# Rebalancing work between engines: last tile's transpose evacuation, the final group's block sums, and the down-weight sign schedule

A Trainium2 kernel in raw Bass, reviewed for correctness before it was run.

## The reference

~~~python
import numpy as np
import jax
import jax.numpy as jnp
def _softmax(x, axis=-1):
    return jax.nn.softmax(x, axis=axis)
def _gelu(x):
    return jax.nn.gelu(x, approximate=True)
def _silu(x):
    return jax.nn.silu(x)
def _sigmoid(x):
    return jax.nn.sigmoid(x)
def _layernorm(x, axis=-1, eps=1e-05):
    m = jnp.mean(x, axis=axis, keepdims=True)
    v = jnp.var(x, axis=axis, keepdims=True)
    return (x - m) / jnp.sqrt(v + eps)
def _scatter_add(tgt, idx, src, axis=0):
    return tgt.at[idx].add(src)
def _segment_sum(src, seg, n):
    return jax.ops.segment_sum(src, seg, n)
kernel_name = 'mk_seq_preln_d1_jaxref_r4_8b9ab8'
def setup_inputs(seed: int=0):
    np.random.seed(seed)
    _w = jnp.asarray
    def _L0_attn_setup():
        import jax, jax.numpy as jnp
        import numpy as np
        B, T, D = (8, 1024, 512)
        K, V = (64, 128)
        def _gated_delta(x, Wq, Wk, Wv, Wo, Wb, bb, Wd, bd):
            q = jnp.einsum('btd,dk->btk', x, Wq)
            k = jnp.einsum('btd,dk->btk', x, Wk)
            v = jnp.einsum('btd,dv->btv', x, Wv)
            beta = jax.nn.sigmoid(jnp.einsum('btd,dk->btk', x, Wb) + bb)
            delta = jax.nn.softplus(jnp.einsum('btd,dk->btk', x, Wd) + bd)
            def step(S, inp):
                qt, kt, vt, bt, dt = inp
                kv = jnp.einsum('bk,bv->bkv', kt, vt)
                S = bt[:, :, None] * S + dt[:, :, None] * kv
                ot = jnp.einsum('bk,bkv->bv', qt, S)
                return (S, ot)
            S0 = jnp.zeros((x.shape[0], Wq.shape[1], Wv.shape[1]), dtype=x.dtype)
            xs = tuple((jnp.swapaxes(a, 0, 1) for a in (q, k, v, beta, delta)))
            _, outs = jax.lax.scan(step, S0, xs)
            out = jnp.swapaxes(outs, 0, 1)
            return jnp.einsum('btv,vd->btd', out, Wo)
        key = jax.random.key(seed)
        ks = jax.random.split(key, 9)
        s_d = 1.0 / np.sqrt(D)
        s_v = 1.0 / np.sqrt(V)
        return {'x': jax.random.normal(ks[0], (B, T, D), dtype=jnp.float32), 'Wq': jax.random.uniform(ks[1], (D, K), jnp.float32, -s_d, s_d), 'Wk': jax.random.uniform(ks[2], (D, K), jnp.float32, -s_d, s_d), 'Wv': jax.random.uniform(ks[3], (D, V), jnp.float32, -s_d, s_d), 'Wo': jax.random.uniform(ks[4], (V, D), jnp.float32, -s_v, s_v), 'Wb': jax.random.uniform(ks[5], (D, K), jnp.float32, -s_d, s_d), 'bb': jax.random.uniform(ks[6], (K,), jnp.float32, -s_d, s_d), 'Wd': jax.random.uniform(ks[7], (D, K), jnp.float32, -s_d, s_d), 'bd': jax.random.uniform(ks[8], (K,), jnp.float32, -s_d, s_d)}
    _L0_attn_in = _L0_attn_setup()
    def _L0_ffn_setup():
        import jax, jax.numpy as jnp
        import numpy as np
        EPS = 1e-08
        def _quantize(w):
            gamma = jnp.mean(jnp.abs(w))
            return jnp.clip(jnp.round(w / (gamma + EPS)), -1.0, 1.0)
        def _bitlinear(x, w):
            return jnp.matmul(x, _quantize(w).T)
        key = jax.random.key(seed)
        k1, k2, k3, k4 = jax.random.split(key, 4)
        d, h = (512, 1408)
        x = jax.random.normal(k1, (4, 512, d), dtype=jnp.float32)
        w1 = jax.random.normal(k2, (h, d), dtype=jnp.float32)
        w2 = jax.random.normal(k3, (h, d), dtype=jnp.float32)
        w3 = jax.random.normal(k4, (d, h), dtype=jnp.float32)
        return {'x': x, 'w1': w1, 'w2': w2, 'w3': w3}
    _L0_ffn_in = _L0_ffn_setup()
    _d = {'L0_attn_x': _L0_attn_in['x'], 'L0_attn_Wq': _L0_attn_in['Wq'], 'L0_attn_Wk': _L0_attn_in['Wk'], 'L0_attn_Wv': _L0_attn_in['Wv'], 'L0_attn_Wo': _L0_attn_in['Wo'], 'L0_attn_Wb': _L0_attn_in['Wb'], 'L0_attn_bb': _L0_attn_in['bb'], 'L0_attn_Wd': _L0_attn_in['Wd'], 'L0_attn_bd': _L0_attn_in['bd'], 'L0_ffn_w1': _L0_ffn_in['w1'], 'L0_ffn_w2': _L0_ffn_in['w2'], 'L0_ffn_w3': _L0_ffn_in['w3']}
    _x0 = _d['L0_attn_x']
    _d['L0_attn_x'] = jax.random.normal(jax.random.fold_in(jax.random.key(seed), 1), (2, 1024, 512), dtype=_x0.dtype)
    del _x0
    return _d
def reference(L0_attn_x, L0_attn_Wq, L0_attn_Wk, L0_attn_Wv, L0_attn_Wo, L0_attn_Wb, L0_attn_bb, L0_attn_Wd, L0_attn_bd, L0_ffn_w1, L0_ffn_w2, L0_ffn_w3):
    def _L0_attn_ref(x, Wq, Wk, Wv, Wo, Wb, bb, Wd, bd):
        import jax, jax.numpy as jnp
        import numpy as np
        B, T, D = (8, 1024, 512)
        K, V = (64, 128)
        def _gated_delta(x, Wq, Wk, Wv, Wo, Wb, bb, Wd, bd):
            q = jnp.einsum('btd,dk->btk', x, Wq)
            k = jnp.einsum('btd,dk->btk', x, Wk)
            v = jnp.einsum('btd,dv->btv', x, Wv)
            beta = jax.nn.sigmoid(jnp.einsum('btd,dk->btk', x, Wb) + bb)
            delta = jax.nn.softplus(jnp.einsum('btd,dk->btk', x, Wd) + bd)
            def step(S, inp):
                qt, kt, vt, bt, dt = inp
                kv = jnp.einsum('bk,bv->bkv', kt, vt)
                S = bt[:, :, None] * S + dt[:, :, None] * kv
                ot = jnp.einsum('bk,bkv->bv', qt, S)
                return (S, ot)
            S0 = jnp.zeros((x.shape[0], Wq.shape[1], Wv.shape[1]), dtype=x.dtype)
            xs = tuple((jnp.swapaxes(a, 0, 1) for a in (q, k, v, beta, delta)))
            _, outs = jax.lax.scan(step, S0, xs)
            out = jnp.swapaxes(outs, 0, 1)
            return jnp.einsum('btv,vd->btd', out, Wo)
        return _gated_delta(x, Wq, Wk, Wv, Wo, Wb, bb, Wd, bd)
    def _L0_ffn_ref(x, w1, w2, w3):
        import jax, jax.numpy as jnp
        import numpy as np
        EPS = 1e-08
        def _quantize(w):
            gamma = jnp.mean(jnp.abs(w))
            return jnp.clip(jnp.round(w / (gamma + EPS)), -1.0, 1.0)
        def _bitlinear(x, w):
            return jnp.matmul(x, _quantize(w).T)
        x1 = _bitlinear(x, w1)
        x2 = _bitlinear(x, w2)
        hidden = jax.nn.sigmoid(x1) * x2
        return _bitlinear(hidden, w3)
    x = L0_attn_x
    x = x + _L0_attn_ref(_layernorm(x, axis=-1), L0_attn_Wq, L0_attn_Wk, L0_attn_Wv, L0_attn_Wo, L0_attn_Wb, L0_attn_bb, L0_attn_Wd, L0_attn_bd)
    x = x + _L0_ffn_ref(_layernorm(x, axis=-1), L0_ffn_w1, L0_ffn_w2, L0_ffn_w3)
    return x
_drawn_inputs = setup_inputs
def setup_inputs(seed=0):
    import zlib
    import numpy as np
    out = dict(_drawn_inputs(seed))
    spreads = {}
    factors = {'L0_attn_bb': 4.417, 'L0_attn_bd': 3.057}
    for name, (base, spread) in spreads.items():
        noise = np.random.default_rng([zlib.crc32(name.encode()), seed]).standard_normal(out[name].shape)
        drawn = base * np.exp(spread * noise) if base else spread * noise
        out[name] = jnp.asarray(drawn.astype(out[name].dtype))
    for name, factor in factors.items():
        out[name] = (out[name] * factor).astype(out[name].dtype)
    return out
~~~

## The kernel before

This version passed the check below.

Parts that the change does not touch are left out, as marked.

~~~python
import concourse.bass as bass
from concourse import mybir
from contextlib import ExitStack
class Steps:
    def __init__(self):
        self.n = 0
    def next(self):
        self.n += 1
        return self.n
def build_gated_delta_ternary_ffn(nc, x, Wq, Wk, Wv, Wo, Wb, bb, Wd, bd, w1, w2, w3, out):
    f32, f16, u32 = mybir.dt.float32, mybir.dt.float16, mybir.dt.uint32
    ALU, ACT, AX = mybir.AluOpType, mybir.ActivationFunctionType, mybir.AxisListType
    B, T, D = x.shape
    K, V, H = Wq.shape[1], Wv.shape[1], w1.shape[0]
    P = 128
    C = T // P
    DT, HT = D // P, H // P
    G = C // 2
    NL = 7
    FRONT = C
    QUICK = (0, 1, 3)
    GATED = 4
    LN_EPS, Q_EPS = 1e-5, 1e-8
    WN = HT * D
    QU = 4
    SL = WN // QU
    XS, XS_FAST = 2048.0, 512.0
    FAST = (1, 2, 3)
    HP = 2 * P
    HS, HS_LAST = 64.0, 16.0
    JD = (HT - 1) // 2
    ROUND = 1.5 * 2.0 ** 23
    QS = 3
# ... lines 34 to 39 left out
    with ctx:
        def sb(name, shape, dt=f32):
            return ctx.enter_context(nc.sbuf_tensor(name, shape, dt))
        def pb(name, dt=f32, n=512):
            return ctx.enter_context(nc.psum_tensor(name, [P, n], dt))
        def sem(name):
            return ctx.enter_context(nc.semaphore(name))
        x_sb = sb("x_sb", [P, B, C, D])
        XT = DT * 512
# ... lines 49 to 56 left out
        X = sb("X", [P, NL, 2 * P])
# ... lines 58 to 85 left out
        GT = sb("GT", [P, P])
        own = sb("own", [P, 2, P])
        S = sb("S", [P, V])
        oT = sb("oT", [P, B, P])
        hid = w_nat[:, 0:WN].bitcast(f16).rearrange("p (j s n) -> p s j n", s=2, j=HT)
        T_END = XT + 3 * H + 3 * HP
        XS_AT = {1: (T_END + 8 * P, T_END + 8 * P + XT), 2: (0, T_END + 8 * P + XT + 6 * HP),
# ... lines 93 to 137 left out
        steps_done = sem("steps_done")
        tile_T = sem("tile_T")
        xnT0_ready, xnT1_ready = sem("xnT0_ready"), sem("xnT1_ready")
        proj_done, v_done, v_stored = sem("proj_done"), sem("v_done"), sem("v_stored")
        z_copied, z_ready, beta_ready, u_ready = (sem("z_copied"), sem("z_ready"), sem("beta_ready"),
                                                  sem("u_ready"))
        stored = sem("stored")
        abs_done, abs_summed, sums_spread = sem("abs_done"), sem("abs_summed"), sem("sums_spread")
        ABS = (slice(0, 2), slice(2, 3))
        ABS_ACT, ABS_ACT_DONE = (3, 4, 2, 5, 6, 7, 8, 9), (6, 8)
# ... lines 148 to 159 left out
        gate_done, up_done = sem("gate_done"), sem("up_done")
        sig_ready, hid_ready, hi_ready, lo_ready = (sem("sig_ready"), sem("hid_ready"), sem("hi_ready"),
                                                    sem("lo_ready"))
        sums_ready, T_ready = sem("sums_ready"), sem("T_ready")
        m1_done, m2_done, m3_done, m4_done, m5_done, m6_done, m7_done = (sem(f"m{n}_done") for n in range(1, 8))
        seeded, u2_ready, u3_ready = sem("seeded"), sem("u2_ready"), sem("u3_ready")
        sig_a_ready, sig_b_ready, up_a_ready, up_b_ready = (sem("sig_a_ready"), sem("sig_b_ready"),
                                                            sem("up_a_ready"), sem("up_b_ready"))
        pool_hid = sem("pool_hid")
        d1_ready, d3_ready, d24_ready, dT_ready = sem("d1_ready"), sem("d3_ready"), sem("d24_ready"), sem("dT_ready")
        dhi_ready, dlo_ready = sem("dhi_ready"), sem("dlo_ready")
        dx_done, dy_done, dv_done, dz_done = sem("dx_done"), sem("dy_done"), sem("dv_done"), sem("dz_done")
        x_read, z_read = sem("x_read"), sem("z_read")
        down_done, y_ready, y_stored = sem("down_done"), sem("y_ready"), sem("y_stored")
        def steady(c):
            return c - len([q for q in QUICK if q < c])
        def kept(c, a, b):
            return store[:, c, a * P:b * P]
        def FG(c, l):
# ... lines 179 to 206 left out
        def scratch(c):
            return (scratch_front if c < GATED else scratch_late)[c % 2]
        def turned(c):
            return xnT[:, c % 2, :, :, :]
        def t_bank(c, b):
            return bank[b]
        def z_bank(c):
# ... lines 214 to 218 left out
        UNITS = HT + DT
        PE_AFTER = {"levels": (2, 7), "o": (4, 9), "wo": (5, 10)}
        DVE_AFTER = {"chain0": (0, 5), "chain1": (0, 5), "masks": (2, 7), "state": (4, 9),
                     "resid": (5, 11), "norm2": (5, 11), "apply": (6, 12), "xlo": (7, 12)}
        ACT_AFTER = {"gt": (2, 7), "oT": (4, 9), "xhi": (7, 12)}
        POOL_AFTER = {"fetch": (0, 3), "norm2": (6, 11), "xlo": (7, 12)}
        SP_AFTER = {"turn": (7, 12)}
        DOWN = 2 * HT
        DVE_NEXT_FAST = {"chain0": (0, 5), "chain1": (0, 5), "masks": (2, 7), "state": (4, 9), "resid": (5, 11),
                         "norm2": (6, 11), "apply": (7, 12), "sums": (None, 12), "xlo": (9, 12), "xloS": (None, 12)}
        ACT_NEXT_FAST = {"gt": (2, 7), "oT": (4, 9), "xhiN": (8, 12), "xhiS": (9, 12)}
        POOL_NEXT_FAST = {"fetch": (0, 3), "norm2": (6, 11), "sums0": (7, None), "sums1": (7, None), "xlo": (7, None)}
        SP_NEXT_FAST = {"turn": (10, 12)}
        PE_FAST = {"levels": (0, 5), "o": (1, 8), "wo": (2, 9)}
        DVE_FAST = {"chain0": (-2, None), "chain1": (-2, None),
# ... lines 234 to 238 left out
        ACT_FAST = {"gt": (0, 6), "oT": (2, 9), "xhiN": (HT, HT + 2), "xhiS": (HT + 1, HT + 2)}
        POOL_FAST = {"fetch": (-1, 0), "sums0": (10, None), "sums1": (11, None), "norm2": (9, HT + 1)}
        SP_FAST = {"turn": (HT, HT + 1)}
# ... lines 242 to 248 left out
                            at.setdefault(key, []).append((s, 2 * g + 2 + k))
            return at
        PE_AT = placed(PE_AFTER, PE_AFTER, PE_FAST)
        DVE_AT = placed(DVE_AFTER, DVE_NEXT_FAST, DVE_FAST)
        ACT_AT = placed(ACT_AFTER, ACT_NEXT_FAST, ACT_FAST)
        POOL_AT = placed(POOL_AFTER, POOL_NEXT_FAST, POOL_FAST)
        SP_AT = placed(SP_AFTER, SP_NEXT_FAST, SP_FAST)
        W12_FRONT = 3
        W12_AT = {0: (3, 4), 1: (5, 6), 2: (7, 8), 3: (9, 10)}
        W3_AT = {4: (0, 1), 5: (2, 3), 6: (4,), 7: (5, 6), 8: (7, 8), 9: (9, 10)}
        R12_AT = {0: (7,), 1: (8,)}
        R12_POOL, R3_POOL = (9, 10), range(2 * DT)
        EXPS_AT = {11: (4,), 12: (5,), 13: (6,)}
        T_AT = {4: (3,), 6: (2,), 8: (4,), HT + 2: (1,)}
        GATES_AT = {12: (5,), 13: (6,)}
        R3_CUT = (0, 5 * P, H)
        def tile(c, b):
            return x_sb[:, b, c, :]
        def xT(g):
# ... lines 268 to 300 left out
        keep_at = ([xs[:, b, :, :].rearrange("p s d -> p (s d)").bitcast(f32) for b in range(B)]
                   + [w_nat[:, WN + at:WN + at + 512] for at in (XS_AT[2][1] + 640, XS_AT[2][1] + 640 + 512, T_END)])
        dsum = [f[:, 0:JD * HP].rearrange("p (j n) -> p j n", j=JD)
                for f in (x_all[:, :, :, :].rearrange("p a b d -> p (a b d)"),
                          x_all[:, :, :, :].rearrange("p a b d -> p (a b d)")[:, JD * HP:2 * JD * HP],
                          X[:, :, :].rearrange("p l n -> p (l n)"),
                          w_proj[:, :, :, :].rearrange("p a t n -> p (a t n)"))]
        dsplit = store[:, :, :].rearrange("p c n -> p (c n)").bitcast(f16)[:, 0:8 * JD * HP].rearrange(
            "p (n s j m) -> p n s j m", n=4, s=2, j=JD)
        DT1, DT2, DT3, DT4 = (w_nat[:, WN + at:WN + at + JD * P].bitcast(f16).rearrange("p (j n) -> p j n", j=JD)
                              for at in (0, JD * P, 2 * JD * P, XS_AT[2][1]))
        d_left, d_right = slice(0, HP), slice(HP, D)
        d_rows, d_rest = slice(0, JD), slice(JD, 2 * JD)
        def hid_f32(g, u):
            return keep_at[u] if g == G - 1 and u < JD else hid32[:, u % 2, :]
        def d_bank(name, t):
# ... lines 317 to 324 left out
        def hid_at(g, part, j, m):
            at = (m % 2 * 2 + m // 2 if g in FAST else m) * P
            return hid[:, part, j, at:at + P]
        def tiles(ap):
            return ap.rearrange("p (t n) -> p t n", t=DT)
        carried = Steps()
# ... lines 331 to 335 left out
        def _(sp_):
# ... lines 337 to 368 left out
            def turn_x(c):
# ... lines 370 to 378 left out
                for b in range(B):
                    sp_.wait_ge((xlo0_ready, xlo1_ready)[b], c + 1)
                    sp_.dma_start_transpose(xT_tile(c, b), halves(c)[:, b, :, :].rearrange("p s n -> p (s n)")
                                            ).then_inc(xT_in, 16)
            def store_half(b, cols, tiles):
                sp_.dma_start(out_v[:, b, tiles, cols], x_sb[:, b, tiles, cols]).then_inc(y_stored, 16)
            def store_blocks(g):
                sp_.wait_ge(y_ready, g * DT + 1)
# ... lines 387 to 429 left out
        def _(pool):
# ... lines 431 to 500 left out
            def round3(k):
                t, h = k % DT, k // DT
                at = nat[2][:, t * H + R3_CUT[h]:t * H + R3_CUT[h + 1]]
                nc.gpsimd.tensor_scalar(at, at, inv[:, 2:3], ROUND, ALU.mult, ALU.add).then_inc(pool_rounded3, 1)
            def norm2(c):
                pool.wait_ge(stats2_ready, c + 1)
# ... lines 507 to 533 left out
            def sums0(c):
                pool.wait_ge(xn2_ready, B * c + 2)
                pool.wait_ge(xhi_ready, B * c)
                pool.wait_ge(xlo0_ready, c)
                pool.wait_ge(tile_T, 2 * C)
                nc.gpsimd.tensor_tensor(xsum[:, 2, :], A11(0), A11(1), ALU.subtract)
                link(nc.gpsimd.tensor_tensor(xsum[:, 0, :], A11(1), A12(1), ALU.add))
            def sums1(c):
                link(nc.gpsimd.tensor_tensor(xsum[:, 1, :], xsum[:, 0, :], A11(0), ALU.subtract))
                nc.gpsimd.tensor_tensor(xsum[:, 3, :], A12(0), xsum[:, 1, :], ALU.subtract).then_inc(sums_ready, 1)
            def hidden_b(g, u):
                n = fast_n(g, u)
                pool.wait_ge(hi_ready, g * HT + u - 1)
                pool.wait_ge(lo_ready, g * HT + u - 1)
                pool.wait_ge(sig_b_ready, n + 1)
                pool.wait_ge(up_b_ready, n + 1)
                nc.gpsimd.tensor_tensor(hid_f32(g, u)[:, HP:2 * HP], sig[:, u % 2, HP:2 * HP], up[:, u % 2, HP:2 * HP],
                                        ALU.mult).then_inc(pool_hid, 1)
            def hidden_a(g, u):
                n = fast_n(g, u)
                pool.wait_ge(sig_a_ready, n + 1)
                pool.wait_ge(up_a_ready, n + 1)
                if g == G - 1 and u > JD + 1:
                    pool.wait_ge(d24_ready, u - JD - 1)
                nc.gpsimd.tensor_tensor(hid_f32(g, u)[:, 0:HP], sig[:, u % 2, 0:HP], up[:, u % 2, 0:HP],
                                        ALU.mult).then_inc(pool_hid, 1)
                if g == G - 1 and u < JD:
                    pool.wait_ge(pool_hid, 2 * n + 2)
                    nc.gpsimd.tensor_tensor(dsum[2][:, u, :], hid_f32(g, u)[:, 0:HP], hid_f32(g, u)[:, HP:2 * HP],
                                            ALU.subtract).then_inc(d3_ready, 1)
                if g == G - 1 and JD <= u < 2 * JD:
                    pool.wait_ge(pool_hid, 2 * n + 2)
                    nc.gpsimd.tensor_tensor(dsum[0][:, u - JD, :], hid_f32(g, u - JD)[:, HP:2 * HP],
                                            hid_f32(g, u)[:, HP:2 * HP], ALU.add).then_inc(d1_ready, 1)
            make_masks(range(3, NL))
            make_masks(range(0, 3))
            norm(2)
            gates(0)
            fetch(0)
            gates(1)
            norm(4)
            fetch(1)
            norm(5)
# ... lines 577 to 584 left out
            for u in range(UNITS):
                for s, c in POOL_AT.get((0, u), ()):
                    if s != "fetch" or c == 3:
                        attn(s, c)
# ... lines 589 to 599 left out
            for g in FAST:
                for k in range(HT + 2):
                    if k > 1:
                        hidden_a(g, k - 2)
                    for s, c in POOL_AT.get((g, k), ()):
                        if (s, c) != ("fetch", 5):
                            attn(s, c)
                    if 1 <= k <= HT:
                        hidden_b(g, k - 1)
                for s, c in POOL_AT.get((g, UNITS - 1), ()):
                    attn(s, c)
                if g == 1:
                    gates(7)
        @block.scalar
        def _(act):
# ... lines 615 to 619 left out
                nc.scalar.dma_start(bias[half(b), 0:1], bb.rearrange("(k o) -> k o", o=1)).then_inc(bias_in, 16)
                nc.scalar.dma_start(bias[half(b), 1:2], bd.rearrange("(k o) -> k o", o=1)).then_inc(bias_in, 16)
            nc.scalar.preload_act_table_set("natural_log_exp_and_others")
            def evacuate_T(c):
                act.wait_ge(tile_T, 2 * c + 1)
                if c > 1:
                    act.wait_ge(v_done, c - 1)
                nc.scalar.activation(turned(c)[:, :, 0, :], tiles(t_bank(c, 0)[:, :]), ACT.Copy
                                     ).then_inc(xnT0_ready, 1)
                if c == C - 1:
                    return
                act.wait_ge(tile_T, 2 * c + 2)
                nc.scalar.activation(turned(c)[:, :, 1, :], tiles(t_bank(c, 1)[:, :]), ACT.Copy
                                     ).then_inc(xnT1_ready, 1)
            def guess(c):
                for b in range(B):
                    root = rs0[:, c, b:b + 1]
                    act.wait_ge(var_ready, B * QUICK.index(c) + b + 1)
                    link(nc.scalar.activation(root, mv[:, c, b, 1:2], ACT.Ln, bias=rconst[:, 0, 0:1]))
                    nc.scalar.activation(root, root, ACT.Exp, scale=-0.5).then_inc(guess_ready, 1)
# ... lines 640 to 644 left out
            def vcopy(c):
                act.wait_ge(v_done, c + 1)
                nc.scalar.activation(kept(c, 4, 6), pd[:, 0:B * V], ACT.Copy).then_inc(v_stored, 1)
            def apply(c):
                act.wait_ge(rstd_ready, steady(c) + 1)
                if c > 1:
                    act.wait_ge(tile_T, 2 * c - 3)
                nc.scalar.activation(xn[:, c % 2, 0, :], tile(c, 0), ACT.Identity, scale=rs[:, c, 0:1],
                                     bias=shift[:, c:c + 1]).then_inc(xn0_ready, 1)
# ... lines 654 to 669 left out
            def absum(i):
# ... lines 671 to 673 left out
                if k > 1:
                    act.wait_ge(abs_done, k - 1)
                nc.scalar.activation(abs_out[k % 2], tiles(nat[n][:, q * SL:(q + 1) * SL]), ACT.Abs,
                                     accum_out=abs_part[:, n, q:q + 1]).then_inc(abs_done, 1)
            def sign12(j):
# ... lines 679 to 697 left out
            def attn(s, c):
# ... lines 699 to 722 left out
                if s == "xhi":
                    if c > 1:
                        act.wait_ge(xT_in, tokens_in(c - 2))
                    if c == 1:
                        act.wait_ge(tile_T, 2 * 7)
                    if c == 3:
                        for n in range(QS):
# ... lines 730 to 735 left out
            guess(0)
            evacuate_T(0)
            guess(1)
            zcopy(0)
            evacuate_T(1)
            act.wait_ge(bias_in, 64)
            link(nc.scalar.activation(bias[:, 0:1], bias[:, 0:1], ACT.Copy, scale=-1.0))
# ... lines 743 to 746 left out
            zcopy(1)
            evacuate_T(2)
            exps(1)
            vcopy(1)
            zcopy(2)
            evacuate_T(3)
            exps(2)
            vcopy(2)
# ... lines 755 to 759 left out
            attn("oT", 0)
            evacuate_T(4)
            exps(3)
            absum(2)
# ... lines 764 to 769 left out
            attn("oT", 1)
            evacuate_T(5)
            absum(7)
            vcopy(4)
            absum(8)
            apply(6)
            zcopy(5)
            evacuate_T(6)
            attn("xhi", 0)
            vcopy(5)
            guess2(1)
            apply(7)
            sign12(0)
            zcopy(6)
            attn("xhi", 1)
            evacuate_T(7)
            sign12(1)
            vcopy(6)
            zcopy(7)
            vcopy(7)
            absum(9)
            sign12(2)
            def group(g):
                for u in range(UNITS):
                    if u < HT:
                        act.wait_ge(gate_done, g * HT + u + 1)
                        if g * HT + u > 1:
                            act.wait_ge(hid_ready, g * HT + u - 1)
                        nc.scalar.activation(sig[:, u % 2, :], bank[2 * u % 3][:, :], ACT.Sigmoid,
                                             scale=1.0 / XS).then_inc(sig_ready, 1)
                    if 1 <= u <= HT:
                        act.wait_ge(hid_ready, g * HT + u)
                        if u == 1 and g > 0:
                            act.wait_ge(down_done, g * DT)
                        nc.scalar.activation(hid[:, 0, u - 1, :], hid32[:, (u - 1) % 2, :],
                                             ACT.Copy).then_inc(hi_ready, 1)
                    for s, c in ACT_AT.get((g, u), ()):
                        attn(s, c)
                    if g == 0:
                        for j in W12_AT.get(u, ()):
                            sign12(j)
                        for j in W3_AT.get(u, ()):
                            sign3(j)
                    if u == 11:
                        nc.scalar.preload_act_table_set("natural_log_exp_and_others")
                    for c in EXPS_AT.get(u, ()):
                        exps(c)
                    if u == 13:
                        nc.scalar.preload_act_table_set("sigmoid_and_others")
            def seed(g, u):
                n = fast_n(g, u)
                act.wait_ge(m1_done, n + 1)
                if u > 1:
# ... lines 823 to 840 left out
            def sigmoid_a(g, u):
                n = fast_n(g, u)
                act.wait_ge(m2_done, n + 1)
                if n > 1:
                    act.wait_ge(pool_hid, 2 * (n - 1))
                nc.scalar.activation(sig[:, u % 2, 0:HP], bank_c(u)[:, 0:HP], ACT.Sigmoid,
                                     scale=1.0 / XS_FAST).then_inc(sig_a_ready, 1)
            def sigmoid_b(g, u):
                n = fast_n(g, u)
                act.wait_ge(m4_done, n + 1)
                if n > 1:
                    act.wait_ge(pool_hid, 2 * (n - 2) + 1)
                nc.scalar.activation(sig[:, u % 2, HP:2 * HP], bank_a(u)[:, 0:HP], ACT.Sigmoid,
                                     scale=1.0 / XS_FAST).then_inc(sig_b_ready, 1)
            def hidden_hi(g, u):
                act.wait_ge(pool_hid, 2 * (fast_n(g, u) + 1))
                if u == 0:
                    act.wait_ge(down_done, g * DT)
                nc.scalar.activation(hid[:, 0, u, :], hid_f32(g, u), ACT.Copy).then_inc(hi_ready, 1)
            def down_hi_early():
                act.wait_ge(d24_ready, JD)
                nc.scalar.activation(dsplit[:, 1, 0, :, :], dsum[1], ACT.Copy).then_inc(dhi_ready, 1)
                act.wait_ge(d1_ready, JD)
                nc.scalar.activation(dsplit[:, 0, 0, :, :], dsum[0], ACT.Copy).then_inc(dhi_ready, 1)
            def down_hi_late():
                act.wait_ge(d3_ready, JD)
                nc.scalar.activation(dsplit[:, 2, 0, :, :], dsum[2], ACT.Copy).then_inc(dhi_ready, 1)
                nc.scalar.activation(dsplit[:, 3, 0, :, :], dsum[3], ACT.Copy).then_inc(dhi_ready, 1)
            def fast_group(g):
                for k in range(HT + 1):
                    if k > 0:
                        keep_u3(g, k - 1)
# ... lines 873 to 876 left out
                    if k == 0:
                        keep_u2(g, k)
                    for s, c in ACT_AT.get((g, k), ()):
                        attn(s, c)
                    if 0 < k < HT:
# ... lines 882 to 892 left out
                for u in range(HT + 1, UNITS):
                    for s, c in ACT_AT.get((g, u), ()):
                        attn(s, c)
                    if (g, u) == (1, HT + 1):
# ... lines 897 to 906 left out
        def _(dve):
# ... lines 908 to 920 left out
            def quick_norm2(c):
                dve.wait_ge(guess2_ready, 1)
                link(nc.vector.scalar_tensor_tensor(rs1[:, C + c, 0, :], mv2[:, c, :, 1], LN_EPS, rs0[:, C + c, :],
                                                    ALU.add, ALU.mult))
                link(nc.vector.scalar_tensor_tensor(rs1[:, C + c, 1, :], rs1[:, C + c, 0, :], -0.5 * XS,
                                                    rs0[:, C + c, :], ALU.mult, ALU.mult))
                nc.vector.scalar_tensor_tensor(rs2[:, c, :], rs1[:, C + c, 1, :], 1.5 * XS, rs0[:, C + c, :],
                                               ALU.add, ALU.mult).then_inc(rstd2_ready, 1)
            def quick_stats(c):
                for b in range(B):
# ... lines 931 to 935 left out
            def quick_apply(c):
                for b in range(B):
                    guess, scaled, root = rs0[:, c, b:b + 1], rs1[:, c, 0, b:b + 1], rs1[:, c, 1, b:b + 1]
                    dve.wait_ge(guess_ready, B * QUICK.index(c) + b + 1)
                    link(nc.vector.scalar_tensor_tensor(scaled, mv[:, c, b, 1:2], LN_EPS, guess, ALU.add, ALU.mult))
                    link(nc.vector.scalar_tensor_tensor(root, scaled, -0.5, guess, ALU.mult, ALU.mult))
                    link(nc.vector.scalar_tensor_tensor(rs[:, c, b:b + 1], root, 1.5, guess, ALU.add, ALU.mult))
                    if c > 1:
                        dve.wait_ge(tile_T, 2 * c - 3 + b)
                    nc.vector.tensor_scalar(xn[:, c % 2, b, :], tile(c, b), mv[:, c, b, 0:1], rs[:, c, b:b + 1],
                                            ALU.subtract, ALU.mult).then_inc((xn0_ready, xn1_ready)[b], 1)
            def evacuate_second(c):
                dve.wait_ge(tile_T, 2 * c + 2)
                dve.wait_ge(v_done, c - 1)
                nc.vector.tensor_copy(turned(c)[:, :, 1, :], tiles(t_bank(c, 1)[:, :])).then_inc(xnT1_ready, 1)
            def mean_var(c):
                for b in range(B):
                    dve.wait_ge(xb_in[c][b], 16)
                statistics(c, stats, mv, stats_ready)
            def apply(c):
                dve.wait_ge(rstd_ready, steady(c) + 1)
                if c > 1:
                    dve.wait_ge(tile_T, 2 * c - 2)
                nc.vector.tensor_scalar(xn[:, c % 2, 1, :], tile(c, 1), mv[:, c, 1, 0:1], rs[:, c, 1:2],
                                        ALU.subtract, ALU.mult).then_inc(xn1_ready, 1)
            def gates(c):
                s = scratch(c)
                dve.wait_ge(z_ready, c + 1)
                nc.vector.tensor_scalar(s.u_1, s.e_d, 1.0, -1.0, ALU.add, ALU.add).then_inc(u_ready, 1)
                link(nc.vector.tensor_scalar(s.e_b, s.e_b, 1.0, None, ALU.add))
                nc.vector.reciprocal(kept(c, 3, 4), s.e_b).then_inc(beta_ready, 1)
            def absum(i):
                n, q = i // QU, i % QU
                dve.wait_ge(w_in[n][q // 2], 16)
                return nc.vector.tensor_reduce(abs_part[:, n, q:q + 1], nat[n][:, q * SL:(q + 1) * SL], AX.X,
                                               ALU.add, apply_absolute_value=True)
            def sum_up(which):
                dve.wait_ge(abs_done, ABS_ACT_DONE[which])
                nc.vector.tensor_reduce(abs_sum[:, ABS[which]], abs_part[:, ABS[which], :], AX.X,
                                        ALU.add).then_inc(abs_summed, 1)
            def steps(which):
                dve.wait_ge(sums_spread, which + 1)
                link(nc.vector.tensor_scalar(gamma[:, ABS[which]], sums_at(which), 1.0 / (H * D), Q_EPS,
                                             ALU.mult, ALU.add))
                nc.vector.reciprocal(inv[:, ABS[which]], gamma[:, ABS[which]]).then_inc(steps_done, 1)
                dve.wait_ge(steps_done, which + 1)
            def round12(j):
                for n in range(2):
                    at = nat[n][:, j * D:(j + 1) * D]
                    done = nc.vector.tensor_scalar(at, at, inv[:, n:n + 1], ROUND, ALU.mult, ALU.add)
                done.then_inc(rounded12, 1)
            def chain(c, levels):
# ... lines 988 to 1136 left out
            attn("apply", 0)
            mean_var(7)
            steps(0)
            attn("norm2", 1)
            round12(0)
            quick_norm2(1)
            apply(7)
            attn("xlo", 0)
            attn("apply", 1)
            evacuate_second(C - 1)
            attn("xlo", 1)
            round12(1)
            gates(2)
            round12(2)
            absum(10)
            link(absum(11))
            round12(3)
            round12(4)
            sum_up(1)
# ... lines 1156 to 1158 left out
            def weight_sum(n):
# ... lines 1160 to 1163 left out
                if n == 2:
                    done = nc.vector.tensor_tensor(T2, T3, gate_w[0], ALU.add)
                if n == 4:
                    done = nc.vector.tensor_tensor(T4, gate_w[1], T2, ALU.subtract)
# ... lines 1168 to 1172 left out
            def add_out(g, m):
                y = tile(2 * g + m // 2, m % 2)
                dve.wait_ge(down_done, g * DT + m + 1)
                nc.vector.scalar_tensor_tensor(y, down_bank(g, m)[:, :], 1.0 / HS, y, ALU.mult, ALU.add
                                               ).then_inc(y_ready, 1)
            def group(g):
                for u in range(UNITS):
# ... lines 1180 to 1192 left out
                    if u >= HT:
                        for s, c in DVE_AT.get((g, u), ()):
                            attn(s, c)
                        if u == HT:
                            gates(4)
                        add_out(g, u - HT)
                    if u > HT:
                        for c in GATES_AT.get(u, ()):
                            gates(c)
                    if u < HT:
                        for s, c in DVE_AT.get((g, u), ()):
                            attn(s, c)
                    if g == FAST[0] - 1:
                        for n in T_AT.get(u, ()):
                            weight_sum(n)
                    if g == 0:
                        for j in R12_AT.get(u, ()):
                            round12(j)
                        if u == 1:
                            steps(1)
            def up_b(g, u):
# ... lines 1214 to 1216 left out
                if n > 1:
                    dve.wait_ge(pool_hid, 2 * (n - 2) + 1)
                nc.vector.scalar_tensor_tensor(up[:, u % 2, HP:2 * HP], bank_c(u)[:, 0:HP], hs(g) / XS_FAST,
                                               u3_kept[:, :], ALU.mult, ALU.add).then_inc(up_b_ready, 1)
            def up_a(g, u):
                n = fast_n(g, u)
                dve.wait_ge(m3_done, n + 1)
                dve.wait_ge(u2_ready, n + 1)
                if n > 1:
                    dve.wait_ge(pool_hid, 2 * (n - 1))
                nc.vector.scalar_tensor_tensor(up[:, u % 2, 0:HP], bank_c(u)[:, 0:HP], hs(g) / XS_FAST,
                                               u2_kept[:, u % 2, :], ALU.mult, ALU.add).then_inc(up_a_ready, 1)
            def hidden_lo(g, u):
                dve.wait_ge(hi_ready, g * HT + u + 1)
                nc.vector.tensor_tensor(hid[:, 1, u, :], hid_f32(g, u), hid[:, 0, u, :],
                                        ALU.subtract).then_inc(lo_ready, 1)
            def down_weights(n):
# ... lines 1234 to 1236 left out
                if n == 1:
                    done = nc.vector.tensor_tensor(DT2, DT3, left[:, d_rows, :], ALU.add)
                if n == 2:
                    done = nc.vector.tensor_tensor(DT4, left[:, d_rest, :], DT2, ALU.subtract)
                if n == 3:
                    done = nc.vector.tensor_tensor(DT1, right[:, d_rows, :], left[:, d_rows, :], ALU.subtract)
                done.then_inc(dT_ready, 1)
                dve.wait_ge(dT_ready, n + 1)
            def down_sums(g, p):
                dve.wait_ge(d1_ready, p + 1)
                dve.wait_ge(pool_hid, 2 * fast_n(g, JD + p) + 2)
                link(nc.vector.tensor_tensor(dsum[1][:, p, :], dsum[0][:, p, :], hid_f32(g, p)[:, 0:HP], ALU.subtract))
                nc.vector.tensor_tensor(dsum[3][:, p, :], hid_f32(g, JD + p)[:, 0:HP], dsum[1][:, p, :],
                                        ALU.subtract).then_inc(d24_ready, 1)
            def down_lo(n, nth):
                dve.wait_ge(dhi_ready, nth)
                nc.vector.tensor_tensor(dsplit[:, n, 1, :, :], dsum[n], dsplit[:, n, 0, :, :],
                                        ALU.subtract).then_inc(dlo_ready, 1)
            def add_block(g, b, cols, name, t=None):
                if t is None:
                    y = x_sb[:, b, 2 * g:2 * g + 2, cols]
                    part = {"x": pab[0], "y": pab[1], "v": pco[0]}[name][:, :].rearrange("p (t n) -> p t n", t=2)
                else:
                    y = x_sb[:, b, 2 * g + t, cols]
                    part = d_bank(name, t)
                return nc.vector.scalar_tensor_tensor(y, part, 1.0 / HS_LAST, y, ALU.mult, ALU.add)
            def down_group(g):
                dve.wait_ge(dx_done, 1)
# ... lines 1265 to 1291 left out
            def fast_group(g):
                for k in range(HT + 1):
                    for s, c in DVE_AT.get((g, k), ()):
                        attn(s, c)
                    if k > 0:
                        up_b(g, k - 1)
                    for s, c in DVE_AT.get((g, k + 0.5), ()):
                        attn(s, c)
                    if k > 1:
                        hidden_lo(g, k - 2)
                    if g == G - 1 and JD <= k - 3:
                        down_sums(g, k - 3 - JD)
                    if g == G - 1 and k == HT:
                        down_sums(g, JD - 1)
                    if k > 0:
                        up_a(g, k - 1)
                    if g == G - 1 and 2 <= k < 6:
                        down_weights(k - 2)
                if g == G - 1:
                    down_group(g)
                    return
                for s, c in DVE_AT.get((g, HT + 1), ()):
                    attn(s, c)
                hidden_lo(g, HT - 1)
                for u in range(HT, UNITS):
                    for s, c in DVE_AT.get((g, DOWN + u - HT), ()):
                        attn(s, c)
                    if u > HT + 1:
                        for s, c in DVE_AT.get((g, u), ()):
                            attn(s, c)
                    add_out(g, u - HT)
# ... lines 1323 to 1330 left out
        def _(pe):
            pe.wait_ge(consts, 1)
            def transposes(c, b):
                pe.wait_ge((xn0_ready, xn1_ready)[b], c + 1)
                if c > 0:
                    pe.wait_ge((xnT0_ready, xnT1_ready)[b], c)
                for t in range(DT):
                    done = nc.tensor.transpose(t_bank(c, b)[:, t * P:(t + 1) * P], xn[:, c % 2, b, t * P:(t + 1) * P],
                                               ident[:, :])
                done.then_inc(tile_T, 1)
            def project_z(c):
                pe.wait_ge(xnT0_ready, c + 1)
                pe.wait_ge(xnT1_ready, c + 1)
                if c > 0:
                    pe.wait_ge(z_copied, c)
                for a, w in enumerate((wqk, wbd)):
                    for t in range(DT):
                        done = nc.tensor.matmul(z_bank(c)[:, a * 256:(a + 1) * 256], w[:, t, :],
                                                turned(c)[:, t, :, :], start=t == 0, stop=t == DT - 1)
                done.then_inc(proj_done, 1)
            def project_v(c, batches=range(B)):
                if c > 0:
                    pe.wait_ge(v_stored, c)
                for b in batches:
                    for t in range(DT):
                        done = nc.tensor.matmul(pd[:, b * V:(b + 1) * V], turned(c)[:, t, b, :], wv[:, t, :],
                                                start=t == 0, stop=t == DT - 1)
                if b == B - 1:
                    done.then_inc(v_done, 1)
            def spread(which):
                pe.wait_ge(abs_summed, which + 1)
# ... lines 1362 to 1364 left out
            def attn(s, c):
# ... lines 1366 to 1410 left out
                if s == "wo":
# ... lines 1412 to 1414 left out
                    else:
                        pe.wait_ge(xnT0_ready, 5)
                        pe.wait_ge(xnT1_ready, 5)
                    for b in range(B):
# ... lines 1419 to 1511 left out
            PARTS_IN_TURN = [(part, j) for part in range(2) for j in range(HT)]
            LATE_LAST = ([(part, j) for part in range(2) for j in range(HT - 3)]
# ... lines 1514 to 1533 left out
            def down_blocks(g):
                N = 4 * JD
# ... lines 1536 to 1545 left out
                done.then_inc(dx_done, 1)
                pe.wait_ge(hi_ready, g * HT + 2 * JD)
                pe.wait_ge(lo_ready, g * HT + 2 * JD)
                for n in range(N):
                    half_block("y", plain(0, 1), left[:, d_rest, :], n, True)
                pe.wait_ge(dT_ready, 4)
                for n in range(N):
                    half_block("v", plain(1, 1), DT4, n, True)
# ... lines 1554 to 1683 left out
_INS = ['L0_attn_x', 'L0_attn_Wq', 'L0_attn_Wk', 'L0_attn_Wv', 'L0_attn_Wo', 'L0_attn_Wb', 'L0_attn_bb',
        'L0_attn_Wd', 'L0_attn_bd', 'L0_ffn_w1', 'L0_ffn_w2', 'L0_ffn_w3']
def kernel(**inputs):
# ... lines 1687 to 1693 left out
    for name in _INS:
        a = _np.ascontiguousarray(inputs[name])
        arrays[f"in_{name}_dram"] = a
        args.append(nc.dram_tensor(f"in_{name}_dram", a.shape, _mybir.dt.from_np(a.dtype),
                                   kind="ExternalInput").ap())
    x = inputs['L0_attn_x']
    out = nc.dram_tensor("out_0_dram", x.shape, _mybir.dt.float32, kind="ExternalOutput").ap()
# ... lines 1701 to 1704 left out
~~~

## The change

The change moves work between engines to shorten the critical path. The Vector engine now evacuates both halves of the last transposed tile, so ScalarE no longer stops for it. The first block sum of the final down projection moves from GpSimd to the Vector engine, next to the sums that consume it, which removes the semaphore `d1_ready`. ScalarE also quantises the down weights earlier, ahead of the attention step of the same unit.

~~~diff
--- before.py
+++ after.py
@@ -165,9 +165,9 @@
         seeded, u2_ready, u3_ready = sem("seeded"), sem("u2_ready"), sem("u3_ready")
         sig_a_ready, sig_b_ready, up_a_ready, up_b_ready = (sem("sig_a_ready"), sem("sig_b_ready"),
                                                             sem("up_a_ready"), sem("up_b_ready"))
         pool_hid = sem("pool_hid")
-        d1_ready, d3_ready, d24_ready, dT_ready = sem("d1_ready"), sem("d3_ready"), sem("d24_ready"), sem("dT_ready")
+        d3_ready, d24_ready, dT_ready = sem("d3_ready"), sem("d24_ready"), sem("dT_ready")
         dhi_ready, dlo_ready = sem("dhi_ready"), sem("dlo_ready")
         dx_done, dy_done, dv_done, dz_done = sem("dx_done"), sem("dy_done"), sem("dv_done"), sem("dz_done")
         x_read, z_read = sem("x_read"), sem("z_read")
         down_done, y_ready, y_stored = sem("down_done"), sem("y_ready"), sem("y_stored")
@@ -254,9 +254,9 @@
         POOL_AT = placed(POOL_AFTER, POOL_NEXT_FAST, POOL_FAST)
         SP_AT = placed(SP_AFTER, SP_NEXT_FAST, SP_FAST)
         W12_FRONT = 3
         W12_AT = {0: (3, 4), 1: (5, 6), 2: (7, 8), 3: (9, 10)}
-        W3_AT = {4: (0, 1), 5: (2, 3), 6: (4,), 7: (5, 6), 8: (7, 8), 9: (9, 10)}
+        W3_AT = {4: (0, 1), 5: (2, 3), 6: (4, 5, 6), 7: (7, 8), 8: (9, 10)}
         R12_AT = {0: (7,), 1: (8,)}
         R12_POOL, R3_POOL = (9, 10), range(2 * DT)
         EXPS_AT = {11: (4,), 12: (5,), 13: (6,)}
         T_AT = {4: (3,), 6: (2,), 8: (4,), HT + 2: (1,)}
@@ -546,26 +546,22 @@
                 pool.wait_ge(hi_ready, g * HT + u - 1)
                 pool.wait_ge(lo_ready, g * HT + u - 1)
                 pool.wait_ge(sig_b_ready, n + 1)
                 pool.wait_ge(up_b_ready, n + 1)
+                if g == G - 1 and u > JD + 1:
+                    pool.wait_ge(d24_ready, u - JD - 1)
                 nc.gpsimd.tensor_tensor(hid_f32(g, u)[:, HP:2 * HP], sig[:, u % 2, HP:2 * HP], up[:, u % 2, HP:2 * HP],
                                         ALU.mult).then_inc(pool_hid, 1)
             def hidden_a(g, u):
                 n = fast_n(g, u)
                 pool.wait_ge(sig_a_ready, n + 1)
                 pool.wait_ge(up_a_ready, n + 1)
-                if g == G - 1 and u > JD + 1:
-                    pool.wait_ge(d24_ready, u - JD - 1)
                 nc.gpsimd.tensor_tensor(hid_f32(g, u)[:, 0:HP], sig[:, u % 2, 0:HP], up[:, u % 2, 0:HP],
                                         ALU.mult).then_inc(pool_hid, 1)
                 if g == G - 1 and u < JD:
                     pool.wait_ge(pool_hid, 2 * n + 2)
                     nc.gpsimd.tensor_tensor(dsum[2][:, u, :], hid_f32(g, u)[:, 0:HP], hid_f32(g, u)[:, HP:2 * HP],
                                             ALU.subtract).then_inc(d3_ready, 1)
-                if g == G - 1 and JD <= u < 2 * JD:
-                    pool.wait_ge(pool_hid, 2 * n + 2)
-                    nc.gpsimd.tensor_tensor(dsum[0][:, u - JD, :], hid_f32(g, u - JD)[:, HP:2 * HP],
-                                            hid_f32(g, u)[:, HP:2 * HP], ALU.add).then_inc(d1_ready, 1)
             make_masks(range(3, NL))
             make_masks(range(0, 3))
             norm(2)
             gates(0)
@@ -625,10 +621,8 @@
                 if c > 1:
                     act.wait_ge(v_done, c - 1)
                 nc.scalar.activation(turned(c)[:, :, 0, :], tiles(t_bank(c, 0)[:, :]), ACT.Copy
                                      ).then_inc(xnT0_ready, 1)
-                if c == C - 1:
-                    return
                 act.wait_ge(tile_T, 2 * c + 2)
                 nc.scalar.activation(turned(c)[:, :, 1, :], tiles(t_bank(c, 1)[:, :]), ACT.Copy
                                      ).then_inc(xnT1_ready, 1)
             def guess(c):
@@ -781,9 +775,8 @@
             apply(7)
             sign12(0)
             zcopy(6)
             attn("xhi", 1)
-            evacuate_T(7)
             sign12(1)
             vcopy(6)
             zcopy(7)
             vcopy(7)
@@ -802,15 +795,15 @@
                         if u == 1 and g > 0:
                             act.wait_ge(down_done, g * DT)
                         nc.scalar.activation(hid[:, 0, u - 1, :], hid32[:, (u - 1) % 2, :],
                                              ACT.Copy).then_inc(hi_ready, 1)
-                    for s, c in ACT_AT.get((g, u), ()):
-                        attn(s, c)
                     if g == 0:
                         for j in W12_AT.get(u, ()):
                             sign12(j)
                         for j in W3_AT.get(u, ()):
                             sign3(j)
+                    for s, c in ACT_AT.get((g, u), ()):
+                        attn(s, c)
                     if u == 11:
                         nc.scalar.preload_act_table_set("natural_log_exp_and_others")
                     for c in EXPS_AT.get(u, ()):
                         exps(c)
@@ -859,9 +852,8 @@
                 nc.scalar.activation(hid[:, 0, u, :], hid_f32(g, u), ACT.Copy).then_inc(hi_ready, 1)
             def down_hi_early():
                 act.wait_ge(d24_ready, JD)
                 nc.scalar.activation(dsplit[:, 1, 0, :, :], dsum[1], ACT.Copy).then_inc(dhi_ready, 1)
-                act.wait_ge(d1_ready, JD)
                 nc.scalar.activation(dsplit[:, 0, 0, :, :], dsum[0], ACT.Copy).then_inc(dhi_ready, 1)
             def down_hi_late():
                 act.wait_ge(d3_ready, JD)
                 nc.scalar.activation(dsplit[:, 2, 0, :, :], dsum[2], ACT.Copy).then_inc(dhi_ready, 1)
@@ -943,11 +935,13 @@
                     if c > 1:
                         dve.wait_ge(tile_T, 2 * c - 3 + b)
                     nc.vector.tensor_scalar(xn[:, c % 2, b, :], tile(c, b), mv[:, c, b, 0:1], rs[:, c, b:b + 1],
                                             ALU.subtract, ALU.mult).then_inc((xn0_ready, xn1_ready)[b], 1)
-            def evacuate_second(c):
+            def evacuate_T(c):
+                dve.wait_ge(v_done, c - 1)
+                dve.wait_ge(tile_T, 2 * c + 1)
+                nc.vector.tensor_copy(turned(c)[:, :, 0, :], tiles(t_bank(c, 0)[:, :])).then_inc(xnT0_ready, 1)
                 dve.wait_ge(tile_T, 2 * c + 2)
-                dve.wait_ge(v_done, c - 1)
                 nc.vector.tensor_copy(turned(c)[:, :, 1, :], tiles(t_bank(c, 1)[:, :])).then_inc(xnT1_ready, 1)
             def mean_var(c):
                 for b in range(B):
                     dve.wait_ge(xb_in[c][b], 16)
@@ -1142,9 +1136,9 @@
             quick_norm2(1)
             apply(7)
             attn("xlo", 0)
             attn("apply", 1)
-            evacuate_second(C - 1)
+            evacuate_T(C - 1)
             attn("xlo", 1)
             round12(1)
             gates(2)
             round12(2)
@@ -1242,10 +1236,11 @@
                     done = nc.vector.tensor_tensor(DT1, right[:, d_rows, :], left[:, d_rows, :], ALU.subtract)
                 done.then_inc(dT_ready, 1)
                 dve.wait_ge(dT_ready, n + 1)
             def down_sums(g, p):
-                dve.wait_ge(d1_ready, p + 1)
                 dve.wait_ge(pool_hid, 2 * fast_n(g, JD + p) + 2)
+                link(nc.vector.tensor_tensor(dsum[0][:, p, :], hid_f32(g, p)[:, HP:2 * HP],
+                                             hid_f32(g, JD + p)[:, HP:2 * HP], ALU.add))
                 link(nc.vector.tensor_tensor(dsum[1][:, p, :], dsum[0][:, p, :], hid_f32(g, p)[:, 0:HP], ALU.subtract))
                 nc.vector.tensor_tensor(dsum[3][:, p, :], hid_f32(g, JD + p)[:, 0:HP], dsum[1][:, p, :],
                                         ALU.subtract).then_inc(d24_ready, 1)
             def down_lo(n, nth):
@@ -1298,16 +1293,16 @@
                     for s, c in DVE_AT.get((g, k + 0.5), ()):
                         attn(s, c)
                     if k > 1:
                         hidden_lo(g, k - 2)
-                    if g == G - 1 and JD <= k - 3:
-                        down_sums(g, k - 3 - JD)
                     if g == G - 1 and k == HT:
                         down_sums(g, JD - 1)
                     if k > 0:
                         up_a(g, k - 1)
                     if g == G - 1 and 2 <= k < 6:
                         down_weights(k - 2)
+                    if g == G - 1 and JD <= k - 2 and k < HT:
+                        down_sums(g, k - 2 - JD)
                 if g == G - 1:
                     down_group(g)
                     return
                 for s, c in DVE_AT.get((g, HT + 1), ()):
~~~

## The check

The check is the build for the chip, then a run in the instruction-level simulator with its race detector on. The run must end, and the outputs must be finite and agree with the reference within bounds. The ways it can end:

A. it passes
B. a data race: two accesses to the same memory (SBUF, PSUM or DRAM) that nothing orders, a PSUM bank conflict among them
C. a semaphore race: a wait that different increments can meet, or an increment or clear that is not ordered with a wait and can change what the wait sees
D. deadlock or hang: instructions wait on each other for ever, whether the build finds the cycle, the simulator stops, or the run times out
E. NaN or inf turns up in an output or on the way
F. wrong values: finite, but they differ from the reference by more than the check allows
G. a read of memory that was never written or still holds another tile's data, or an access out of bounds
H. the build refuses the kernel: no space, an operand or instruction that the hardware rules do not allow, or a check of the builder such as low-precision accumulation
I. the chip stops the program with an error

## The review, before the run

Sizes used: C=8, HT=11, JD=5, G=4, so the final group is g=3.

**`hid32` reuse in the final group (riskiest visible part).**
- For u ≥ 5, `hid_f32` alternates two slots. `down_sums(p)` now reads both halves of u=5+p on the Vector engine, and the next writer of that slot is u=7+p.
- GpSimd runs `hidden_b(u)` before `hidden_a(u)`. The wait `d24_ready >= u - JD - 1`, guarded by `u > JD + 1`, now sits in `hidden_b`. For u=7 it asks for 1, for u=10 it asks for 4, which is p+1 each time.
- It therefore guards the upper half directly, and the lower half by GpSimd's program order.
- The `d24_ready` increment is on the third instruction of `down_sums`. The new add is linked before it, so its read has finished by then.

**Deadlock among GpSimd, Vector and ScalarE at g=3.**
- `down_sums` runs at k=7..10 for p=0..3, after `up_a(k-1)`. p=4 runs at k=11, before `up_a(10)`. That is five calls with no repeat.
- `hidden_b(7)` needs `down_sums(0)`, which needs `up_a(6)` and `hidden_a(5)`. GpSimd has already passed `hidden_a(6)`, which needed `up_a(6)` anyway.
- The pattern repeats: `hidden_b(u)` needs `down_sums(u-7)`, which needs `hidden_a(u-2)`, earlier in GpSimd order.
- At k=11, `down_sums(4)` needs `hidden_a(9)`, which needs `up_a(9)` from k=10. `hidden_b(10)` needs only a count of 4. No cycle.

**`dsum[0]`.**
- The Vector engine now writes it after `pool_hid` reaches `2 * fast_n(g, JD + p) + 2`. It thereby inherits what GpSimd had seen when it used to write there.
- `hidden_lo(5)` has also waited for ScalarE in this group.
- `down_hi_early` waits `d24_ready >= JD`, and the linked adds to `dsum[0]` precede those increments. Dropping its `d1_ready` wait is safe.
- `down_lo` still follows `dhi_ready`. The arithmetic is the same fp32 add.

**Removed self-wait in `hidden_a`.** It ordered only the moved add. Rewrites of `hid32` still wait on `hi_ready` and `lo_ready`.

**`evacuate_T(7)` on the Vector engine.**
- The old Vector code already waited for `tile_T >= 16` and `v_done >= 6` at this point. The new code waits for 6, then 15, then 16, so it asks for nothing new.
- `v_done >= 6` frees the slot of tile 5.
- `xnT0_ready` now gets seven increments from ScalarE and the eighth from the Vector engine. `transposes(7, 0)` waits for `xnT0_ready >= 7` before `tile_T` can reach 15, so the two sources are ordered. `xnT1_ready` already used this scheme.
- `project_z(7)` waits for both before its matmuls, so neither transpose bank is reused early.
- ScalarE loses its `tile_T` wait. `sign12(1)` still follows `round12(1)`, which comes after the evacuation on the Vector engine, and `zcopy(7)` follows the projection. Later ScalarE writes stay ordered.

**Sign schedule in group 0.**
- The new `W3_AT` still covers j=0..10 once each, in order.
- `sign3(5)` and `sign3(6)` move from u=7 to u=6, where they presumably need all eight `round3` pieces.
- Formerly `sign3(5)` at u=7 preceded `xhiN(2)` at u=8, which GpSimd's `xlo(2)` presumably needs. The rounding must therefore already precede GpSimd's unit-7 steps.
- A possible GpSimd predecessor in sight, `norm2(2)`, needs Vector statistics from u=6. Those depend on ScalarE's sigmoid and hidden copy of u=6, both still ahead of the signs.
- At u=4, `sign3(0)` now precedes `oT(2)`. A cycle would need the first rounding to depend on `oT(2)`. GpSimd's `norm2(2)` does so through the residual, but it sits at unit 6.
- `gt(2)` now follows `sign12(7)` and `sign12(8)`, whose rounding is at Vector units 0 and 1.
- ScalarE reads of `nat[2]` only move earlier relative to later overwrites, which helps.

**Least trust.** The compressed `W3_AT` together with the ScalarE reorder deserves the least. The bodies of `sign3`, GpSimd's placement of `round3` and SP's consumption of the signs are not shown. A staging hazard or a cyclic wait there cannot be fully excluded. A left-out use of `d1_ready` or `evacuate_second` would fail the build, but none is visible.

Shapes, dtypes and initialisation are unchanged: the moved copies use the same views, and every `dsum[0]` row is written before it is read.

Chances: A 0.81, B 0.06, C 0.03, D 0.05, E 0.01, F 0.02, G 0.01, H 0.01, I 0.00.

Forecast: A.

## The result

The version passed the check. It also gave the right result on a Trainium2 chip.

## An earlier try

An earlier version of this change failed with a data race:

~~~text
RaceCondition: Single-core race (core 0)
WRITE(xnT) without proper synchronization with prior op READ(xnT) which is DVE instruction #514, but this WRITE is only synchronized with DVE instructions through #512.
Prior Instruction I-3233 : DVE TensorTensor wait:S[pool_hid]>=56 out=[dt.float32@x_all_set:[[3072, 128], [1, 256]]] in=[dt.float32@xs_set+256:[[1024, 128], [1, 256]], dt.float32@xnT_set+1792:[[2048, 128], [1, 256]]] op=AluOpType.add  update:S[dve_steps]++1
Current Instruction I-1035 :  PL TensorTensor wait:S[up_b_ready]>=30 out=[dt.float32@xnT_set+1792:[[2048, 128], [1, 256]]] in=[dt.float32@xnT_set+768:[[2048, 128], [1, 256]], dt.float32@q12_set+768:[[1536, 128], [1, 256]]] op=AluOpType.mult  update:S[pool_hid]++1
~~~

From that version to this one:

~~~diff
--- before.py
+++ after.py
@@ -541,26 +541,26 @@
             def sums1(c):
                 link(nc.gpsimd.tensor_tensor(xsum[:, 1, :], xsum[:, 0, :], A11(0), ALU.subtract))
                 nc.gpsimd.tensor_tensor(xsum[:, 3, :], A12(0), xsum[:, 1, :], ALU.subtract).then_inc(sums_ready, 1)
             def hidden_b(g, u):
                 n = fast_n(g, u)
                 pool.wait_ge(hi_ready, g * HT + u - 1)
                 pool.wait_ge(lo_ready, g * HT + u - 1)
                 pool.wait_ge(sig_b_ready, n + 1)
                 pool.wait_ge(up_b_ready, n + 1)
+                if g == G - 1 and u > JD + 1:
+                    pool.wait_ge(d24_ready, u - JD - 1)
                 nc.gpsimd.tensor_tensor(hid_f32(g, u)[:, HP:2 * HP], sig[:, u % 2, HP:2 * HP], up[:, u % 2, HP:2 * HP],
                                         ALU.mult).then_inc(pool_hid, 1)
             def hidden_a(g, u):
                 n = fast_n(g, u)
                 pool.wait_ge(sig_a_ready, n + 1)
                 pool.wait_ge(up_a_ready, n + 1)
-                if g == G - 1 and u > JD + 1:
-                    pool.wait_ge(d24_ready, u - JD - 1)
                 nc.gpsimd.tensor_tensor(hid_f32(g, u)[:, 0:HP], sig[:, u % 2, 0:HP], up[:, u % 2, 0:HP],
                                         ALU.mult).then_inc(pool_hid, 1)
                 if g == G - 1 and u < JD:
                     pool.wait_ge(pool_hid, 2 * n + 2)
                     nc.gpsimd.tensor_tensor(dsum[2][:, u, :], hid_f32(g, u)[:, 0:HP], hid_f32(g, u)[:, HP:2 * HP],
                                             ALU.subtract).then_inc(d3_ready, 1)
             make_masks(range(3, NL))
             make_masks(range(0, 3))
             norm(2)
@@ -1288,26 +1288,26 @@
                 for k in range(HT + 1):
                     for s, c in DVE_AT.get((g, k), ()):
                         attn(s, c)
                     if k > 0:
                         up_b(g, k - 1)
                     for s, c in DVE_AT.get((g, k + 0.5), ()):
                         attn(s, c)
                     if k > 1:
                         hidden_lo(g, k - 2)
-                    if g == G - 1 and JD <= k - 3:
-                        down_sums(g, k - 3 - JD)
                     if g == G - 1 and k == HT:
                         down_sums(g, JD - 1)
                     if k > 0:
                         up_a(g, k - 1)
                     if g == G - 1 and 2 <= k < 6:
                         down_weights(k - 2)
+                    if g == G - 1 and JD <= k - 2 and k < HT:
+                        down_sums(g, k - 2 - JD)
                 if g == G - 1:
                     down_group(g)
                     return
                 for s, c in DVE_AT.get((g, HT + 1), ()):
                     attn(s, c)
                 hidden_lo(g, HT - 1)
                 for u in range(HT, UNITS):
                     for s, c in DVE_AT.get((g, DOWN + u - HT), ()):
                         attn(s, c)
~~~

## Which parts matter

Each of these was run through the same check:

- the change without its part at lines 169 to 258 (from `d1_ready, d3_ready, d24_ready, dT_ready = sem("d1_ready"), sem("d3_rea`) of the kernel before: passed the check
- the change without its part at lines 947 to 1146 (from `def evacuate_second(c):`) of the kernel before: deadlocked ("DeadlockException: Deadlock detected! / simulate(): machine quiescent with 22 timeline(s) still parked — deadlock: /   core 0 I-1278: parked on SemWait { wait: SyncWait { sync_type: semaphore, id: 144, ant_name: Some("proj_done"), wait_mode: sem_ge_imm, wait_value: Some(8), wait_reg: None }, receive_overhead_ns: 8 }")

## Why

**Block sums of the final group.** The delicate place is the two-slot buffer behind `hid_f32(g, u)`, which alternates by `u % 2` once u ≥ JD = 5.

- Before the change, the Vector engine's `down_sums` read only the lower halves `[:, 0:HP]`. GpSimd itself read the upper halves and then rewrote them. A `d24_ready` wait in `hidden_a`, which writes the lower half, was enough.
- Moving the add to the Vector engine made this read of the upper halves a cross-engine one as well. (`hidden_lo` already read both halves there, guarded by `lo_ready`.)

The earlier try shows the slip: the wait stayed in `hidden_a`.

- Its reader waits for `pool_hid` ≥ 56. With `2 * fast_n(g, JD + p) + 2` that is n = 27. If n counts 11 units per fast group from g = 1 (the body of `fast_n` is left out), this is g = 3, u = 5, p = 0.
- Its writer is GpSimd's multiply waiting for `up_b_ready` ≥ 30, so n = 29, which is `hidden_b(3, 7)`. Units 5 and 7 share a slot, and both instructions name `xnT_set+1792`.
- In that version `down_sums(g, k - 3 - JD)` placed p = 0 at k = 8, after `up_b(g, 7)`. The semaphore that `hidden_b(7)` waited on therefore came from before the read.

Two differences remove the race.

- `hidden_b` now has `pool.wait_ge(d24_ready, u - JD - 1)` for u > 6, so u = 7..10 ask for 1..4. That count comes from the third instruction of `down_sums(p)`, p = u − 7, and the new add is linked ahead of it.
- `down_sums` moved to k = 7..10 for p = 0..3. `down_sums(p)` now stands before `up_b(g, 7 + p)`, so `up_b_ready` also comes after the read.

`hidden_a(u)` follows `hidden_b(u)` on GpSimd, so the lower half is covered too. The sum for p = 4 reads unit 9, and no unit 11 rewrites that slot. Neither difference was run alone, so which one suffices is not settled.

**No cycle.** GpSimd's order is `hidden_a(k-2)`, then `hidden_b(k-1)`. `hidden_b(7)` waits for `down_sums(0)`, whose own wait asks for `hidden_a(5)`, one GpSimd trip earlier. On the Vector engine it also stands behind `up_a(6)`, which `hidden_a(6)`, ahead of `hidden_b(7)` on GpSimd, needs anyway. The same offset holds up to u = 10. On the last trip `down_sums(4)` needs `hidden_a(9)`, and `hidden_b(10)` asks for a count of 4 only.

**`dsum[0]`.** `down_hi_early` no longer waits for `d1_ready`. `act.wait_ge(d24_ready, JD)` covers it, since each of the five increments follows that row's add.

**Last evacuation.** `turned(7)` reuses tile 5's slot. `dve.wait_ge(v_done, c - 1)` asks for 6, which `project_v(5)` supplies. ScalarE makes seven `xnT0_ready` increments, for tiles 0 to 6, and the Vector engine makes the eighth. That eighth needs `tile_T` ≥ 15, and `transposes(7, 0)` waits for `xnT0_ready` ≥ 7 first. The two sources therefore cannot overtake each other.

The run without the Vector engine's part decides that the pair belongs together. ScalarE's `evacuate_T(7)` is gone and `evacuate_second` fills only half 1. In code order, `project_z(7)` begins with `pe.wait_ge(xnT0_ready, c + 1)`, asking for 8, and increments `proj_done` at its end. Only seven increments are ever made, so TensorE stays there and the instruction parked on `proj_done` ≥ 8 waits for TensorE. This is a missing producer, not a cycle.

**Sign schedule.** With the part holding `W3_AT` taken out, the check also passes, so the signs placed before the attention steps work with the old and the new table. The new table with the old order was not run. The bodies of `sign3` and of the waits on the rounding are left out, so the margin there is not visible.

## On a chip

This version also gave the right result on a Trainium2 chip, as reported with the run; how often it was run is not shown. A simulator pass alone does not show real engine timing, and same-engine hazards exist on the chip: the Trainium skill's page "VectorE: DVE Perf Modes" measures stale reads between consecutive Vector instructions with no semaphore. The new add feeds the next instruction through `link`, whose body is left out, though the race report shows the add updating `dve_steps`.

## The review in hindsight

The forecast was right. The deciding step was the first item: it saw that `down_sums` "now reads both halves of u=5+p on the Vector engine", found the next writer at u=7+p, and computed that the wait moved into `hidden_b` asks for p+1. It then placed the lower half behind GpSimd's program order. That is exactly the pair in the earlier try's race report.

The count for the last evacuation was also sound: seven increments from ScalarE, the eighth from the Vector engine, ordered through `transposes(7, 0)`. The deadlocked run confirms that the eighth is needed.

One reservation did not come true. The review gave "Least trust" to the compressed `W3_AT` together with the ScalarE reorder, because the bodies there are not shown. The full change passes with both, and the run without the `W3_AT` part passes too; the caution itself was reasonable. The only failures shown lie in the slot reuse and in the evacuation hand-over, both of which the review had already closed correctly.

It also did not note that the new position of `down_sums`, ahead of `up_b(g, 7 + p)`, is a second ordering through `up_b_ready`. That is an omission without effect on the result.

## What to carry to other kernels

When a read moves from one engine to another, list every later writer of those bytes and find which ones were ordered only after the old reader. Where a wait guarded only one half of a buffer, check that this wait or another ordering after the moved read now stands before the writer of each half; in the earlier try nothing did so for the upper half. When an evacuation moves between engines, count the increments of its semaphore over all tiles from both engines; here, removing one producer without adding the other left the last count unmet and the run deadlocked.
